# A change to a kernel

A Trainium2 kernel in Tile for eight cores. Each change is traced through the code before it is run; then its result is given, and at the end why.

## The inputs

From the reference program:

~~~python
kernel_name = 'mk_prb_d2_jaxref_r4_7aa8d6'
~~~

The reference program's inputs, by name, type and shape, before any split over the cores:

~~~text
L0_attn_x: bfloat16 [2, 2048, 256]
L0_attn_w_qkv: bfloat16 [256, 768]
L0_attn_w_out: bfloat16 [256, 256]
L0_ffn_w1: bfloat16 [1024, 256]
L0_ffn_b1: bfloat16 [1024]
L0_ffn_w2: bfloat16 [256, 1024]
L0_ffn_b2: bfloat16 [256]
L1_attn_time_mix_k: bfloat16 [256]
L1_attn_time_mix_v: bfloat16 [256]
L1_attn_time_mix_r: bfloat16 [256]
L1_attn_W_k: bfloat16 [256, 256]
L1_attn_W_v: bfloat16 [256, 256]
L1_attn_W_r: bfloat16 [256, 256]
L1_attn_W_o: bfloat16 [256, 256]
L1_attn_time_decay: bfloat16 [256]
L1_attn_time_first: bfloat16 [256]
L1_ffn_router: bfloat16 [256, 8]
L1_ffn_experts_gate: bfloat16 [8, 256, 128]
L1_ffn_experts_up: bfloat16 [8, 256, 128]
L1_ffn_experts_down: bfloat16 [8, 128, 256]
L1_ffn_shared_gate: bfloat16 [256, 256]
L1_ffn_shared_up: bfloat16 [256, 256]
L1_ffn_shared_down: bfloat16 [256, 256]
~~~

## The kernel

This version passes the check below.

~~~python
import numpy as np
import ml_dtypes
import concourse.bass as bass
import concourse.tile as tile
from concourse import mybir
F32 = mybir.dt.float32
BF = mybir.dt.bfloat16
I32 = mybir.dt.int32
ALU = mybir.AluOpType
ACTF = mybir.ActivationFunctionType
P = 128
NCH = 4
CH = 512
BLK = 128
HB = BLK + 1
SL = 130
GROUPS = [list(range(8))]
NEG = -1.0e30
def input_shard_spec():
    return {"L0_attn_x": ("core_a", None, None)}
def _tables():
    T, D = 2048, 16
    inv = 1.0 / (10000.0 ** (np.arange(0, D, 2, dtype=np.float32) / np.float32(D)))
    fr = np.outer(np.arange(T, dtype=np.float32), inv.astype(np.float32)).astype(np.float32)
    cos, sin = np.cos(fr).T, np.sin(fr).T
    c16 = np.repeat(cos, 2, axis=0)
    s16 = np.repeat(sin, 2, axis=0).copy()
    s16[0::2] *= -1.0
    tq = np.tile(np.concatenate([c16, s16], 0), (4, 1))
    tc_ = np.tile(c16, (8, 1))
    ts_ = np.tile(s16, (8, 1))
    return [np.ascontiguousarray(a).astype(ml_dtypes.bfloat16) for a in (tq, tc_, ts_)]
def kernel(tc, ins, outs):
    nc = tc.nc
    out = outs[0]
    V, S, G, PE, SY = nc.vector, nc.scalar, nc.gpsimd, nc.tensor, nc.sync
    pid = nc.partition_id()
    grp = pid // 4
    j = pid % 4
    tq_d, tc_d, ts_d = [nc.inline_tensor(a, name=n) for a, n in zip(_tables(), ("ropeq", "ropec", "ropes"))]
    ident_np = np.eye(P, dtype=np.float32).astype(ml_dtypes.bfloat16)
    tri_np = np.triu(np.ones((P, P), np.float32)).astype(ml_dtypes.bfloat16)
    cst_d = nc.inline_tensor(np.concatenate([ident_np, tri_np, np.ones((P, P), ml_dtypes.bfloat16) * ml_dtypes.bfloat16(1.0 / 256)], 1), name="cst")
    hm_np = np.ones((8, P, 4), np.float32)
    hm_np[0, :, 0] = 0.0
    hm_np[4, :, 0] = 0.0
    hm_d = nc.inline_tensor(hm_np, name="hmask")
    x = ins["L0_attn_x"][0]
    from contextlib import ExitStack
    ctx = ExitStack()
    with ctx:
        cp = ctx.enter_context(tc.sbuf_pool(name="const", bufs=1))
        wk = ctx.enter_context(tc.sbuf_pool(name="work", bufs=2))
        pp = ctx.enter_context(tc.sbuf_pool(name="probs", bufs=5))
        ps_s = ctx.enter_context(tc.psum_pool(name="ps_s", bufs=2))
        ps_pv = ctx.enter_context(tc.psum_pool(name="ps_pv", bufs=1))
        ps_mm = ctx.enter_context(tc.psum_pool(name="ps_mm", bufs=3))
        def mm_tile():
            return ps_mm.tile([P, 512], F32, name="mm")
        def tr_tile():
            t = ps_mm.tile([P, 1024], BF, name="trp", tag="mm")
            return t
        ET = mybir.EngineType
        ctx.enter_context(tc.manual_schedule(engines={ET.PE, ET.Activation, ET.DVE, ET.Pool, ET.SP}))
        def after(inst, dep):
            tc.add_manual_dep(inst.ins if hasattr(inst, "ins") else inst, (dep.ins if hasattr(dep, "ins") else dep).name,
                              mybir.DependencyInfo(mybir.DependencyClass.Sync, mybir.DependencyReason.DATA), reason="order")
        xo = cp.tile([P, 4, 256], BF, name="xo")
        for c in range(4):
            (SY if c == 0 else G).dma_start(out=xo[:, c, :], in_=x[bass.ds(j * BLK + CH * c, BLK), :])
        cst = cp.tile([P, 3 * P], BF, name="cst")
        SY.dma_start(out=cst[:], in_=cst_d[:, :])
        ident, tri, onesm = cst[:, 0:P], cst[:, P:2 * P], cst[:, 2 * P:3 * P]
        wqkv = ins["L0_attn_w_qkv"]
        wraw = cp.tile([P, 2, 3, 64], BF, name="wraw")
        for s in range(3):
            S.dma_start(out=wraw[:, :, s, :], in_=wqkv.rearrange("(k p) c -> p k c", p=P)[:, :, bass.ds(j * 64 + 256 * s, 64)])
        tq = cp.tile([P, 2048], BF, name="tq")
        tcos = cp.tile([P, 2048], BF, name="tcos")
        tsin = cp.tile([P, 2048], BF, name="tsin")
        def rope_load(c):
            for d, t in ((tq_d, tq), (tc_d, tcos), (ts_d, tsin)):
                SY.dma_start(out=t[:, CH * c:CH * (c + 1)], in_=d[:, CH * c:CH * (c + 1)])
        rope_load(0)
        w1n = cp.tile([P, 8, 256], BF, name="w1n")
        def mid_loads(dep):
            after(SY.dma_start(out=w1n[:], in_=ins["L0_ffn_w1"].rearrange("(n p) d -> p n d", p=P)), dep)
            rope_load(1)
        w2n = cp.tile([P, 2, 1024], BF, name="w2n")
        xh = cp.tile([4, 256], BF, name="xh")
        hm = cp.tile([P, 4], F32, name="hm")
        vecb = cp.tile([P, 24], BF, name="vecb")
        vec = cp.tile([P, 24], F32, name="vec")
        wn = cp.tile([P, 4, 2, 256], BF, name="wn")
        wout = cp.tile([P, 4, 256], BF, name="wout")
        gate = cp.tile([P, 2, 8, P], BF, name="gate")
        up = cp.tile([P, 2, 8, P], BF, name="up")
        down = cp.tile([P, 8, 256], BF, name="down")
        sgu = cp.tile([P, 2, 2, 256], BF, name="sgu")
        sdown = cp.tile([P, 2, 256], BF, name="sdown")
        rout = cp.tile([P, 2, 8], BF, name="rout")
        rout32 = cp.tile([P, 2, 8], F32, name="rout32")
        b1, b2 = vec[:, 0:8], vec[:, 8:10]
        mixv = [vec[:, 10 + 2 * i:12 + 2 * i] for i in range(3)]
        wdec, ufirst = vec[:, 16:18], vec[:, 18:20]
        def late_loads(dep):
            after(SY.dma_start(out=w2n[:], in_=ins["L0_ffn_w2"].rearrange("(n p) d -> p n d", p=P)), dep)
            rope_load(2)
            for i, n in enumerate(("W_k", "W_v", "W_r", "W_o")):
                SY.dma_start(out=wn[:, i, :, :], in_=ins["L1_attn_" + n].rearrange("(n p) d -> p n d", p=P))
            SY.dma_start(out=vecb[:, 0:8], in_=ins["L0_ffn_b1"].rearrange("(n p) -> p n", p=P))
            for i, n in enumerate(("L0_ffn_b2", "L1_attn_time_mix_k", "L1_attn_time_mix_v", "L1_attn_time_mix_r",
                                   "L1_attn_time_decay", "L1_attn_time_first")):
                SY.dma_start(out=vecb[:, 8 + 2 * i:10 + 2 * i], in_=ins[n].rearrange("(n p) -> p n", p=P))
            for hh in range(4):
                SY.dma_start(out=wout[32 * hh:32 * hh + 16, :, :],
                             in_=ins["L0_attn_w_out"].rearrange("(g r) c -> r g c", r=64)[16 * hh:16 * hh + 16, :, :])
            rope_load(3)
            SY.dma_start(out=xh[0:1, :], in_=x[bass.ds((j * BLK + 2047) % 2048, 1), :])
            for c in range(1, 4):
                SY.dma_start(out=xh[c:c + 1, :], in_=x[bass.ds(j * BLK + (CH * c - 1), 1), :])
            SY.dma_start(out=hm[:], in_=hm_d[bass.ds(pid, 1), :, :].rearrange("a p f -> (a p) f"))
            SY.dma_start(out=rout[:], in_=ins["L1_ffn_router"].rearrange("(k p) e -> p k e", p=P))
            for t, n in ((gate, "experts_gate"), (up, "experts_up")):
                for k in range(2):
                    SY.dma_start(out=t[:, k, :, :], in_=ins["L1_ffn_" + n][:, k * P:(k + 1) * P, :].rearrange("e p d -> p e d"))
            SY.dma_start(out=down[:], in_=ins["L1_ffn_experts_down"].rearrange("e p d -> p e d"))
            for i, n in enumerate(("shared_gate", "shared_up")):
                SY.dma_start(out=sgu[:, i, :, :], in_=ins["L1_ffn_" + n].rearrange("(k p) d -> p k d", p=P))
            SY.dma_start(out=sdown[:], in_=ins["L1_ffn_shared_down"].rearrange("(k p) d -> p k d", p=P))
        def rsqrt(vin, shape, pool, nm):
            hv = pool.tile(shape, F32, name=nm + "hv")
            ti = pool.tile(shape, I32, name=nm + "ti")
            y = pool.tile(shape, F32, name=nm + "y")
            a = pool.tile(shape, F32, name=nm + "a")
            V.tensor_scalar(hv[:], vin, 1.0, 1e-5, op0=ALU.mult, op1=ALU.add)
            V.tensor_scalar(ti[:], hv[:].bitcast(I32), 1, None, op0=ALU.logical_shift_right)
            V.tensor_scalar(y[:].bitcast(I32), ti[:], -1.0, float(0x5F3759DF), op0=ALU.mult, op1=ALU.add)
            V.tensor_scalar(hv[:], hv[:], -0.5, None, op0=ALU.mult)
            for _ in range(2):
                V.tensor_tensor(a[:], y[:], y[:], op=ALU.mult)
                V.tensor_tensor(a[:], a[:], hv[:], op=ALU.mult)
                V.scalar_tensor_tensor(y[:], a[:], 1.5, y[:], op0=ALU.add, op1=ALU.mult)
            return y
        wqk = cp.tile([P, 2, 3, 4, 32], BF, name="wqk")
        def wqk_prep():
            for k in range(2):
                q4 = wraw[:, k, 0, :].rearrange("p (h d) -> p h d", d=16)
                k4 = wraw[:, k, 1, :].rearrange("p (h d) -> p h d", d=16)
                for dst, lo, src, sw in ((0, 0, q4, 0), (0, 16, q4, 1), (1, 0, k4, 0), (1, 16, k4, 0), (2, 0, k4, 1), (2, 16, k4, 1)):
                    o = wqk[:, k, dst, :, lo:lo + 16]
                    if sw:
                        G.tensor_copy(o[:, :, 0:16:2], src[:, :, 1:16:2])
                        V.tensor_copy(o[:, :, 1:16:2], src[:, :, 0:16:2])
                    else:
                        (V if lo == 0 else G).tensor_copy(o, src)
        qT = cp.tile([P, 2048], BF, name="qT")
        kT = cp.tile([P, 2048], BF, name="kT")
        vv = cp.tile([P, 16, 4, 32], BF, name="vv")
        xs = [cp.tile([P, 2, P], BF, name=f"xs{c}") for c in range(4)]
        xg = [cp.tile([P, 8, 2, P], BF, name=f"xg{c}") for c in range(4)]
        xlast = cp.tile([P, 40, 2], BF, name="xlast")
        eps = cp.tile([P, 1], F32, name="eps")
        V.memset(eps[:], 1e-5)
        def ownln(c0, c1):
            n_ = c1 - c0
            st = wk.tile([P, n_, 6], F32, name=f"st{c0}", bufs=1)
            mv = wk.tile([P, n_, 2], F32, name=f"mv{c0}", bufs=1)
            for n in range(n_):
                V.bn_stats(st[:, n, :], xo[:, c0 + n, :])
            for n in range(n_):
                V.bn_aggr(mv[:, n, :], st[:, n, :])
            rs = wk.tile([P, n_], F32, name=f"rs{c0}", bufs=1)
            S.activation(rs[:], mv[:, :, 1], ACTF.Sqrt, bias=eps[:])
            V.reciprocal(rs[:], rs[:])
            xn = wk.tile([P, n_, 256], BF, name=f"xn{c0}", bufs=1)
            for n in range(n_):
                V.tensor_scalar(xn[:, n, :], xo[:, c0 + n, :], mv[:, n, 0:1], rs[:, n:n + 1], op0=ALU.subtract, op1=ALU.mult)
            for n in range(n_):
                tp = tr_tile()
                for m in range(2):
                    PE.transpose(tp[:, m * P:(m + 1) * P], xn[:, n, m * P:(m + 1) * P], ident)
                last = S.copy(xs[c0 + n][:], tp[:, 0:256].rearrange("p (m t) -> p m t", m=2))
            return last
        def xgather(c):
            with tc.collective(replica_groups=GROUPS, shared_outs=[xg[c][:]], sems=1) as cc:
                (sem,) = cc.sems
                inc = cc.remote_dma_broadcast_einops(xg[c][:], xs[c][:], remote_sem=sem, repeat="R p k t -> S p R k t")
                cc.wait_inc(sem, inc, acquire=[xg[c][:]])
        def xlast_copy(c):
            return G.tensor_copy(xlast[:, 8 + 8 * c:16 + 8 * c, :], xg[c][:, :, :, P - 1])
        def prep(c):
            tcols = slice(CH * c, CH * (c + 1))
            def xr(k):
                return xg[c][:, bass.ds(grp * 4, 4), k, :]
            def proj(w):
                pt = mm_tile()
                for k in range(2):
                    PE.matmul(pt[:], lhsT=wqk[:, k, w, :, :].rearrange("p h d -> p (h d)"), rhs=xr(k), start=(k == 0), stop=(k == 1))
                return pt
            V.tensor_tensor(qT[:, tcols], proj(0)[:], tq[:, tcols], op=ALU.mult)
            yield 0
            ka = wk.tile([P, CH], BF, name="ka", bufs=1)
            V.tensor_tensor(ka[:], proj(1)[:], tcos[:, tcols], op=ALU.mult)
            yield 0
            kb = wk.tile([P, CH], BF, name="kb", bufs=1)
            V.tensor_tensor(kb[:], proj(2)[:], tsin[:, tcols], op=ALU.mult)
            V.tensor_tensor(kT[:, tcols], ka[:], kb[:], op=ALU.add)
            yield 0
            pv = mm_tile()
            for n in range(4):
                for k in range(2):
                    PE.matmul(pv[:, n * 64:(n + 1) * 64], lhsT=xg[c][:, bass.ds(grp * 4 + n, 1), k, :].rearrange("p a t -> p (a t)"), rhs=wraw[:, k, 2, :],
                              start=(k == 0), stop=(k == 1))
            V.tensor_copy(vv[:, 4 * c:4 * c + 4, :, 0:16], pv[:, 0:256].rearrange("p (n h d) -> p n h d", n=4, h=4))
            yield 0
        osend = [cp.tile([P, 8, SL], BF, name=f"osend{i}") for i in range(2)]
        ohalo = cp.tile([P, 1], BF, name="ohalo")
        V.memset(ohalo[:], 0.0)
        recvs = [cp.tile([P, 8, SL], BF, name=f"recv{i}") for i in range(4)]
        pvts = {}
        def qk(c, kb, hp):
            r = kb - 4 * c
            qs = 128 * r if r > 0 else 0
            n = 512 - qs
            sc = ps_s.tile([P, 2, 512], F32, name="sc")
            for h2 in range(2):
                h = 2 * hp + h2
                PE.matmul(sc[:, h2, 0:n], lhsT=kT[32 * h:32 * h + 32, kb * P:(kb + 1) * P],
                          rhs=qT[32 * h:32 * h + 32, CH * c + qs:CH * (c + 1)], start=True, stop=True)
            pr = pp.tile([P, 2, 512], BF, name="pr")
            S.activation(pr[:, :, 0:n], sc[:, :, 0:n], ACTF.Exp, scale=0.25)
            if r >= 0:
                G.affine_select(out=pr[:, :, 0:P], in_=pr[:, :, 0:P], pattern=[[0, 2], [1, P]], compare_op=ALU.is_ge,
                                fill=0.0, base=0, channel_multiplier=-1)
            return pr
        def pv_mm(c, kb, prs):
            r = kb - 4 * c
            qs = 128 * r if r > 0 else 0
            n = 512 - qs
            if kb == 0:
                pvts[c] = ps_pv.tile([P, 512], F32, name="pvt")
            pvt = pvts[c]
            for hp in range(2):
                for h2 in range(2):
                    h = 2 * hp + h2
                    PE.matmul(pvt[32 * h:32 * h + 32, qs:512], lhsT=vv[:, kb, h, :], rhs=prs[hp][:, h2, 0:n],
                              start=(kb == 0), stop=(kb == 4 * c + 3), skip_group_check=True)
        def norm(c):
            pvt = pvts[c]
            ot = wk.tile([P, 16, 32], F32, name="ot", bufs=1)
            V.transpose(ot[:].rearrange("p b r -> p (b r)"), pvt[:])
            rc = wk.tile([P, 16], F32, name="rc")
            V.reciprocal(rc[:], ot[:, :, 16])
            V.tensor_tensor(on[:, :, 0:16], ot[:, :, 0:16], rc[:].unsqueeze(2).to_broadcast([P, 16, 16]), op=ALU.mult)
            yield 0
            ob = wk.tile([P, 512], BF, name="ob", bufs=1)
            V.transpose(ob[:], on[:].rearrange("p b r -> p (b r)"))
            os_ = osend[c % 2]
            own = os_[:, bass.ds(grp * 4, 4), :]
            V.tensor_copy(own[:, :, 1:HB], ob[:].rearrange("p (s t) -> p s t", s=4))
            V.tensor_copy(own[:, 1:4, 0:1], ob[:].rearrange("p (s t) -> p s t", s=4)[:, 0:3, P - 1:P])
            V.tensor_copy(own[:, 0:1, 0:1], ohalo[:].unsqueeze(1))
            V.tensor_copy(ohalo[:], ob[:, 511:512])
            rv = recvs[c]
            with tc.collective(replica_groups=GROUPS, shared_outs=[rv[:]], sems=1) as cc:
                (sem,) = cc.sems
                inc = cc.remote_dma_broadcast_einops(rv[:], os_[:], remote_sem=sem, rearrange="R p S t -> S p R t")
                cc.wait_inc(sem, inc, acquire=[rv[:]])
            yield 0
        w1T = cp.tile([P, 2, 1024], BF, name="w1T")
        w2T = cp.tile([P, 8, 256], BF, name="w2T")
        al1 = cp.tile([P, 8], F32, name="al1")
        wAB = cp.tile([P, 3, 2, 2, 256], BF, name="wAB")
        woT = cp.tile([P, 2, 256], BF, name="woT")
        woc = cp.tile([P, 4, 256], BF, name="woc")
        fb = cp.tile([P, 2, 4, HB], F32, name="fb")
        fbc = cp.tile([P, 2, 4, HB], F32, name="fbc")
        wdec_rep = cp.tile([P, 2, P], F32, name="wdec_rep")
        w128 = cp.tile([P, 2, 4], F32, name="w128")
        wcum = cp.tile([P, 2, P], F32, name="wcum")
        uwc = cp.tile([P, 8], F32, name="uwc")
        on = cp.tile([P, 16, 32], BF, name="on")
        al2 = cp.tile([P, 2], F32, name="al2")
        om = cp.tile([P, 6], F32, name="om")
        fbb = cp.tile([P, 2, 4, HB], BF, name="fbb")
        def memsets():
            for t in osend:
                V.memset(t[:], 0.0)
            V.memset(vv[:, :, :, 16:32], 1.0)
            V.memset(on[:, :, 16:32], 0.0)
            V.memset(xlast[:, 0:8, :], 0.0)
            V.memset(wout[:], 0.0)
            V.memset(zz[:], 0.0)
        sg1, sg2 = w1n, w2n
        def w1sign():
            V.tensor_reduce(al1[:], w1n[:], axis=mybir.AxisListType.X, op=ALU.add, apply_absolute_value=True)
            S.activation(sg1[:], w1n[:], ACTF.Sign)
        def wprep():
            for n in range(8):
                V.tensor_scalar(sg1[:, n, :], sg1[:, n, :], al1[:, n:n + 1], 1.0 / 256, op0=ALU.mult, op1=ALU.mult)
            yield 0
            for m in range(2):
                tp = tr_tile()
                for n in range(8):
                    PE.transpose(tp[:, n * P:(n + 1) * P], sg1[:, n, m * P:(m + 1) * P], ident)
                V.tensor_copy(w1T[:, m, :], tp[:])
                yield 0
            V.tensor_reduce(al2[:], w2n[:], axis=mybir.AxisListType.X, op=ALU.add, apply_absolute_value=True)
            S.activation(sg2[:], w2n[:], ACTF.Sign)
            yield 0
            for n in range(2):
                V.tensor_scalar(sg2[:, n, :], sg2[:, n, :], al2[:, n:n + 1], 1.0 / 1024, op0=ALU.mult, op1=ALU.mult)
            for n in range(2):
                tp = tr_tile()
                for kk in range(8):
                    PE.transpose(tp[:, kk * P:(kk + 1) * P], sg2[:, n, kk * P:(kk + 1) * P], ident)
                V.tensor_copy(w2T[:, :, n * P:(n + 1) * P], tp[:].rearrange("p (k d) -> p k d", k=8))
                yield 0
        def wprep2():
            V.tensor_copy(vec[:, 0:20], vecb[:, 0:20])
            V.tensor_scalar(om[:], vec[:, 10:16], -1.0, 1.0, op0=ALU.mult, op1=ALU.add)
            for i in range(4):
                tp = tr_tile()
                for m in range(2):
                    for n in range(2):
                        PE.transpose(tp[:, m * 256 + n * P:m * 256 + (n + 1) * P], wn[:, i, n, m * P:(m + 1) * P], ident)
                for m in range(2):
                    src = tp[:, m * 256:(m + 1) * 256]
                    if i == 3:
                        V.tensor_scalar(woT[:, m, :], src, 0.5 / (1.0 + 1e-9), None, op0=ALU.mult)
                    else:
                        V.tensor_scalar(wAB[:, i, 0, m, :], src, mixv[i][:, m:m + 1], None, op0=ALU.mult)
                        V.tensor_scalar(wAB[:, i, 1, m, :], src, om[:, 2 * i + m:2 * i + m + 1], None, op0=ALU.mult)
                yield 0
            rsum = wk.tile([P, 4], F32, name="rsum", bufs=1)
            V.tensor_reduce(rsum[:], wout[:], axis=mybir.AxisListType.X, op=ALU.add)
            V.tensor_scalar(rsum[:], rsum[:], 1.0 / 256, None, op0=ALU.mult)
            for g in range(4):
                V.tensor_scalar(woc[:, g, :], wout[:, g, :], rsum[:, g:g + 1], None, op0=ALU.subtract)
            yield 0
            for m in range(2):
                V.tensor_scalar(wdec_rep[:, m, :], zz[:], wdec[:, m:m + 1], None, op0=ALU.add)
                V.tensor_tensor_scan(wcum[:, m, :], wdec_rep[:, m, :], zz[:], 0.0, op0=ALU.add, op1=ALU.add)
            V.tensor_scalar(w128[:], wdec_rep[:, :, 0:4], 128.0, None, op0=ALU.mult)
            uw = wk.tile([P, 2], F32, name="uw", bufs=1)
            V.tensor_tensor(uw[:], wdec, ufirst, op=ALU.add)
            V.tensor_scalar(uwc[:, 0:2], uw[:], 30.0, None, op0=ALU.add)
            V.tensor_scalar(uwc[:, 2:4], uw[:], -30.0, None, op0=ALU.add)
            V.tensor_scalar(uwc[:, 4:6], uw[:], -0.5, None, op0=ALU.mult)
            V.tensor_scalar(uwc[:, 6:8], wdec, -1.0, None, op0=ALU.mult)
            V.tensor_copy(rout32[:], rout[:])
            V.tensor_scalar(sdown[:], sdown[:], 0.5, None, op0=ALU.mult)
            yield 0
        def ffn_in():
            for c in range(4):
                G.tensor_copy(xno[:, :, c, 1:HB], xs[c][:])
                G.tensor_copy(xno[:, :, c, 0:1], xlast[:, bass.ds(grp * 4 + (j + 3) % 4 + (j + 3) // 4 * 8 + 8 * c, 1), :].rearrange("p a k -> p k a"))
            yield 0
            for m in range(2):
                tp = tr_tile()
                for c in range(4):
                    PE.transpose(tp[:, c * P:(c + 1) * P], xo[:, c, m * P:(m + 1) * P], ident)
                PE.transpose(tp[:, 512:516], xh[:, m * P:(m + 1) * P], ident[0:4, 0:4])
                V.tensor_copy(xoT[:, m, :, 1:HB], tp[:, 0:512].rearrange("p (c t) -> p c t", c=4))
                V.tensor_copy(xoT[:, m, :, 0:1], tp[:, 512:516].unsqueeze(2))
                yield 0
        xno = wk.tile([P, 2, 4, HB], BF, name="xno", bufs=1)
        xoT = wk.tile([P, 2, 4, HB], BF, name="xoT", bufs=1)
        hg = wk.tile([P, 8, 2, 2 * HB], BF, name="hg", bufs=1)
        def ffn_hidden():
            for m in range(8):
                ph = ps_s.tile([P, 2, 512], F32, name="sc")
                for half in range(2):
                    for k in range(2):
                        PE.matmul(ph[:, half, 0:2 * HB], lhsT=w1T[:, k, m * P:(m + 1) * P],
                                  rhs=xno[:, k, 2 * half:2 * half + 2, :].rearrange("p c t -> p (c t)"), start=(k == 0), stop=(k == 1))
                S.activation(hg[:, m, :, :], ph[:, :, 0:2 * HB], ACTF.Gelu, bias=b1[:, m:m + 1])
        def ffn_out():
            for half in range(2):
                for n in range(2):
                    pf = mm_tile()
                    for k in range(8):
                        PE.matmul(pf[:, 0:2 * HB], lhsT=w2T[:, k, n * P:(n + 1) * P], rhs=hg[:, k, half, :], start=(k == 0), stop=(k == 7))
                    V.scalar_tensor_tensor(fb[:, n, 2 * half:2 * half + 2, :].rearrange("p c t -> p (c t)"), pf[:, 0:2 * HB], b2[:, n:n + 1],
                                           xoT[:, n, 2 * half:2 * half + 2, :].rearrange("p c t -> p (c t)"), op0=ALU.add, op1=ALU.add)
                    V.tensor_copy(fbb[:, n, 2 * half:2 * half + 2, :].rearrange("p c t -> p (c t)"), fb[:, n, 2 * half:2 * half + 2, :].rearrange("p c t -> p (c t)"))
                    yield 0
                pm = mm_tile()
                for n in range(2):
                    PE.matmul(pm[:, 0:2 * HB], lhsT=onesm, rhs=fbb[:, n, 2 * half:2 * half + 2, :].rearrange("p c t -> p (c t)"), start=(n == 0), stop=(n == 1))
                for n in range(2):
                    V.tensor_tensor(fbc[:, n, 2 * half:2 * half + 2, :].rearrange("p c t -> p (c t)"),
                                    fb[:, n, 2 * half:2 * half + 2, :].rearrange("p c t -> p (c t)"), pm[:, 0:2 * HB], op=ALU.subtract)
                yield 0
        pcar = cp.tile([P, 2, 1], F32, name="pcar")
        qcar = cp.tile([P, 2, 1], F32, name="qcar")
        zz = cp.tile([P, P], F32, name="zz")
        V.memset(pcar[:], NEG)
        V.memset(qcar[:], 0.0)
        ql = cp.tile([P, 2, P + 1], F32, name="ql")
        qa = cp.tile([P, 2, P + 1], F32, name="qa")
        V.memset(ql[:, :, 0:1], 0.0)
        V.memset(qa[:, :, 0:1], 1.0)
        def exchange(src, shape, nm):
            dst = wk.tile([P, 8] + shape, F32, name=nm)
            with tc.collective(replica_groups=GROUPS, shared_outs=[dst[:]], sems=1) as cc:
                (sem,) = cc.sems
                inc = cc.remote_dma_broadcast_einops(dst[:], src[:], remote_sem=sem, repeat="R p f -> S p R f")
                cc.wait_inc(sem, inc, acquire=[dst[:]])
            return dst
        def piece(c):
            rv = recvs[c]
            tail = c == 3
            own = [rv[:, bass.ds(grp * 4 + r, 1), :].rearrange("p a t -> p (a t)") for r in range(4)]
            pa = mm_tile()
            for n in range(2):
                for r in range(4):
                    PE.matmul(pa[:, n * 256:n * 256 + HB], lhsT=woc[:, r, n * P:(n + 1) * P], rhs=own[r][:, 0:HB], start=(r == 0), stop=(r == 3))
            xc = wk.tile([P, 2, HB], F32, name="xc")
            V.tensor_tensor(xc[:], pa[:].rearrange("p (n t) -> p n t", n=2)[:, :, 0:HB], fbc[:, :, c, :], op=ALU.add)
            sq = wk.tile([P, 2, HB], BF, name="sq")
            V.tensor_tensor(sq[:], xc[:], xc[:], op=ALU.mult)
            yield 1.3
            pvr = mm_tile()
            for n in range(2):
                PE.matmul(pvr[:, 0:1], lhsT=sq[:, n, 1:HB], rhs=onesm[:, 0:1], start=(n == 0), stop=(n == 1))
            for n in range(2):
                PE.matmul(pvr[:, 1:2], lhsT=sq[:, n, 0:1].to_broadcast([P, P]), rhs=onesm[:, 0:1], start=(n == 0), stop=(n == 1))
            rs = rsqrt(pvr[:, 0:2], [P, 2], wk, "l1")
            rsh = wk.tile([P, 2], BF, name="rsh")
            V.tensor_copy(rsh[:, 0:1], rs[:, 0:1])
            V.tensor_tensor(rsh[:, 1:2], rs[:, 0:1], rsh[:, 0:1], op=ALU.subtract)
            yield 2.6
            prs = mm_tile()
            for i in range(2):
                PE.matmul(prs[:, 0:P], lhsT=rsh[:, i:i + 1].to_broadcast([P, P]), rhs=ident, start=(i == 0), stop=(i == 1))
            rsb = prs[:, 0:P].unsqueeze(1).to_broadcast([P, 2, P])
            xb = wk.tile([P, 2, HB], BF, name="xn1b")
            V.tensor_tensor(xb[:, :, 1:HB], xc[:, :, 1:HB], rsb, op=ALU.mult)
            if c == 0:
                V.tensor_scalar(xb[:, :, 0], xc[:, :, 0], rs[:, 1:2], hm[:, 0:1], op0=ALU.mult, op1=ALU.mult)
            else:
                V.tensor_scalar(xb[:, :, 0], xc[:, :, 0], rs[:, 1:2], None, op0=ALU.mult)
            xnf = wk.tile([P, 2, P], F32, name="xn1f")
            V.tensor_tensor(xnf[:], xc[:, :, 1:HB], rsb, op=ALU.mult)
            yield 1.3
            pkv, pr3 = mm_tile(), mm_tile()
            for i in range(3):
                for e in range(2):
                    o = pr3[:, e * P:(e + 1) * P] if i == 2 else pkv[:, (2 * i + e) * P:(2 * i + e + 1) * P]
                    first = True
                    for m in range(2):
                        for ab in range(2):
                            PE.matmul(o, lhsT=wAB[:, i, ab, m, e * P:(e + 1) * P],
                                      rhs=xb[:, m, (1 - ab):(1 - ab) + P], start=first, stop=(m == 1 and ab == 1))
                            first = False
                if i == 0:
                    yield 0
                if i == 1:
                    kv = wk.tile([P, 2, 2, P], F32, name="kv")
                    V.tensor_copy(kv[:].rearrange("p a e t -> p (a e t)"), pkv[:])
                    kk, v_ = kv[:, 0], kv[:, 1]
                    pl = wk.tile([P, 2, P + 1], F32, name="pl")
                    for m in range(2):
                        V.tensor_tensor_scan(pl[:, m, 1:], wdec_rep[:, m, :], kk[:, m, :], NEG, op0=ALU.add, op1=ALU.max)
                    pe_ = wk.tile([P, 2], F32, name="pend")
                    V.tensor_copy(pe_[:], pl[:, :, P])
                    pall = exchange(pe_, [2], "pall")
                    yield 0
            for m in range(2):
                PE.matmul(pr3[:, 256:264], lhsT=xnf[:, m, :], rhs=rout32[:, m, :], start=(m == 0), stop=(m == 1))
            rt = wk.tile([P, 2, P], F32, name="rt")
            S.activation(rt[:], pr3[:, 0:256].rearrange("p (e t) -> p e t", e=2), ACTF.Tanh, scale=0.5)
            lg = wk.tile([P, 8], F32, name="lg")
            V.tensor_copy(lg[:], pr3[:, 256:264])
            kw = wk.tile([P, 2, P], F32, name="kw", bufs=1)
            for m in range(2):
                V.tensor_scalar(kw[:, m, :], kk[:, m, :], uwc[:, 6 + m:7 + m], None, op0=ALU.add)
            acts = wk.tile([P, 10, P], BF, name="acts")
            def gu(g, which):
                units = list(range(4 * g, min(4 * g + 4, 10)))
                pt = mm_tile()
                for ui, u in enumerate(units):
                    for k in range(2):
                        lt = (gate, up)[which][:, k, u, :] if u < 8 else sgu[:, which, k, (u - 8) * P:(u - 7) * P]
                        PE.matmul(pt[:, ui * P:(ui + 1) * P], lhsT=lt, rhs=xb[:, k, 1:HB], start=(k == 0), stop=(k == 1))
                return pt
            def gate_act(g, pg):
                w = 512 if g < 2 else 256
                th = wk.tile([P, 512], BF, name="th")
                S.activation(th[:, 0:w], pg[:, 0:w], ACTF.Tanh, scale=0.5)
                s1 = wk.tile([P, 512], BF, name="s1")
                V.scalar_tensor_tensor(s1[:, 0:w], th[:, 0:w], 1.0, pg[:, 0:w], op0=ALU.add, op1=ALU.mult)
                return s1
            def up_act(g, s1, pu):
                w = 512 if g < 2 else 256
                units = list(range(4 * g, min(4 * g + 4, 10)))
                V.tensor_tensor(acts[:, units[0]:units[0] + len(units), :].rearrange("p e t -> p (e t)"), s1[:, 0:w], pu[:, 0:w], op=ALU.mult)
            yield 0
            t8 = wk.tile([P, 8], F32, name="t8")
            V.max(t8[:], lg[:])
            nm = wk.tile([P, 1], F32, name="nm")
            V.tensor_scalar(nm[:], t8[:, 0:1], -1.0, None, op0=ALU.mult)
            pg = gu(0, 0)
            yield 0.5
            ex = wk.tile([P, 8], F32, name="ex")
            sm = wk.tile([P, 1], F32, name="sm")
            S.activation(ex[:], lg[:], ACTF.Exp, bias=nm[:], accum_out=sm[:])
            s1 = gate_act(0, pg)
            pu = gu(0, 1)
            yield 0.5
            chain = wk.tile([P, 2, 5], F32, name="pchain")
            V.tensor_copy(chain[:, :, 0:1], pcar[:])
            for m in range(2):
                V.tensor_tensor_scan(chain[:, m, 1:5], w128[:, m, :], pall[:, bass.ds(grp * 4, 4), m], chain[:, m, 0:1], op0=ALU.add, op1=ALU.max)
            V.tensor_copy(pl[:, :, 0:1], chain[:, :, bass.ds(j, 1)])
            for m in range(2):
                V.scalar_tensor_tensor(pl[:, m, 1:P], wcum[:, m, 0:P - 1], pl[:, m, 0:1], pl[:, m, 1:P], op0=ALU.add, op1=ALU.max)
            d2 = wk.tile([P, 2, P], F32, name="d2", bufs=1)
            V.tensor_tensor(d2[:], pl[:, :, 0:P], kw[:], op=ALU.subtract)
            ee = wk.tile([P, 3, 2, P], F32, name="ee", bufs=1)
            V.tensor_scalar(ee[:, 0], d2[:], 0.0, -30.0, op0=ALU.min, op1=ALU.max)
            V.tensor_scalar(ee[:, 1], d2[:], 0.0, 30.0, op0=ALU.max, op1=ALU.min)
            sp, sn, th1 = ee[:, 0], ee[:, 1], ee[:, 2]
            for m in range(2):
                V.tensor_scalar(th1[:, m, :], d2[:, m, :], uwc[:, m:m + 1], uwc[:, 2 + m:3 + m], op0=ALU.min, op1=ALU.max)
            V.tensor_copy(pcar[:], chain[:, :, 4:5])
            yield 1.6
            S.activation(ee[:, 0], ee[:, 0], ACTF.Exp)
            S.activation(ee[:, 1], ee[:, 1], ACTF.Exp, scale=-1.0)
            for m in range(2):
                S.activation(th1[:, m, :], th1[:, m, :], ACTF.Tanh, scale=0.5, bias=uwc[:, 4 + m:5 + m])
            up_act(0, s1, pu)
            pg = gu(1, 0)
            yield 0.9
            snv = wk.tile([P, 2, P], F32, name="snv", bufs=1)
            V.tensor_tensor(snv[:], sn, v_, op=ALU.mult)
            for m in range(2):
                V.tensor_tensor_scan(ql[:, m, 1:], sp[:, m, :], snv[:, m, :], 0.0, op0=ALU.mult, op1=ALU.add)
                V.tensor_tensor_scan(qa[:, m, 1:], sp[:, m, :], zz[:], 1.0, op0=ALU.mult, op1=ALU.add)
            qe = wk.tile([P, 4], F32, name="qe")
            V.tensor_copy(qe[:, 0:2], qa[:, :, P])
            V.tensor_copy(qe[:, 2:4], ql[:, :, P])
            qall = exchange(qe, [4], "qall")
            yield 0
            s1 = gate_act(1, pg)
            pu = gu(1, 1)
            yield 0
            gg = wk.tile([P, 2, P], F32, name="gg", bufs=1)
            V.tensor_tensor(gg[:], ql[:, :, 0:P], v_, op=ALU.subtract)
            V.scalar_tensor_tensor(gg[:], th1, 1.0, gg[:], op0=ALU.add, op1=ALU.mult)
            V.scalar_tensor_tensor(gg[:], gg[:], 0.5, v_, op0=ALU.mult, op1=ALU.add)
            V.scalar_tensor_tensor(gg[:], rt[:], 1.0, gg[:], op0=ALU.add, op1=ALU.mult)
            up_act(1, s1, pu)
            pg = gu(2, 0)
            yield 0
            V.reciprocal(sm[:], sm[:])
            cf = wk.tile([P, 8], F32, name="cf")
            V.scalar_tensor_tensor(cf[:], lg[:], t8[:, 1:2], ex[:], op0=ALU.is_ge, op1=ALU.mult)
            cfb = wk.tile([P, 8], BF, name="cfb")
            V.tensor_scalar(cfb[:], cf[:], sm[:], 0.5, op0=ALU.mult, op1=ALU.mult)
            hh = wk.tile([P, 2, P], F32, name="hh", bufs=1)
            V.scalar_tensor_tensor(hh[:], th1, 1.0, qa[:, :, 0:P], op0=ALU.add, op1=ALU.mult)
            V.scalar_tensor_tensor(hh[:], rt[:], 1.0, hh[:], op0=ALU.add, op1=ALU.mult)
            s1 = gate_act(2, pg)
            pu = gu(2, 1)
            yield 0.6
            cB = wk.tile([P, 8, P], BF, name="cB", bufs=1)
            for hf in range(2):
                pc = mm_tile()
                for e4 in range(4):
                    e = hf * 4 + e4
                    PE.matmul(pc[:, e4 * P:(e4 + 1) * P], lhsT=cfb[:, e:e + 1].to_broadcast([P, P]), rhs=ident, start=True, stop=True)
                (S.copy if tail else V.tensor_copy)(cB[:, 4 * hf:4 * hf + 4, :].rearrange("p e t -> p (e t)"), pc[:])
                (V if tail else G).tensor_tensor(acts[:, 4 * hf:4 * hf + 4, :], acts[:, 4 * hf:4 * hf + 4, :], cB[:, 4 * hf:4 * hf + 4, :], op=ALU.mult)
                if hf == 0:
                    up_act(2, s1, pu)
                yield 0
            qch = wk.tile([P, 2, 5], F32, name="qch")
            V.tensor_copy(qch[:, :, 0:1], qcar[:])
            for m in range(2):
                V.tensor_tensor_scan(qch[:, m, 1:5], qall[:, bass.ds(grp * 4, 4), m], qall[:, bass.ds(grp * 4, 4), 2 + m], qch[:, m, 0:1],
                                     op0=ALU.mult, op1=ALU.add)
            qi = wk.tile([P, 2, 1], F32, name="qi")
            V.tensor_scalar(qi[:], qch[:, :, bass.ds(j, 1)], 0.5, None, op0=ALU.mult)
            y = wk.tile([P, 2, P], BF, name="y")
            for m in range(2):
                V.scalar_tensor_tensor(y[:, m, :], hh[:, m, :], qi[:, m, :], gg[:, m, :], op0=ALU.mult, op1=ALU.add)
            V.tensor_copy(qcar[:], qch[:, :, 4:5])
            yield 0
            po = mm_tile()
            for r in range(4):
                PE.matmul(po[:, 0:256], lhsT=own[r][:, 1:HB], rhs=wout[:, r, :], start=(r == 0), stop=False, skip_group_check=True)
            for k in range(2):
                PE.matmul(po[:, k * P:(k + 1) * P], lhsT=fbb[:, k, c, 1:HB], rhs=ident, start=False, stop=False, skip_group_check=True)
            yield 0
            for e in range(8):
                PE.matmul(po[:, 0:256], lhsT=acts[:, e, :], rhs=down[:, e, :], start=False, stop=False, skip_group_check=True)
                if e == 3:
                    yield 0
            yield 0
            for k in range(2):
                PE.matmul(po[:, 0:256], lhsT=acts[:, 8 + k, :], rhs=sdown[:, k, :], start=False, stop=False, skip_group_check=True)
            for k in range(2):
                PE.matmul(po[:, 0:256], lhsT=y[:, k, :], rhs=woT[:, k, :], start=False, stop=(k == 1), skip_group_check=True)
            fo = wk.tile([P, 256], BF, name="fo")
            V.tensor_copy(fo[:], po[:, 0:256])
            fall = wk.tile([P, 8, 256], BF, name="fall")
            with tc.collective(replica_groups=GROUPS, shared_outs=[fall[:]], sems=1) as cc:
                (sem,) = cc.sems
                inc = cc.remote_dma_broadcast_einops(fall[:], fo[:], remote_sem=sem, repeat="R p f -> S p R f")
                cc.wait_inc(sem, inc, acquire=[fall[:]])
            for b in range(2):
                SY.dma_start(out=out[b, CH * c:CH * (c + 1), :].rearrange("(r p) f -> p r f", p=P), in_=fall[:, 4 * b:4 * b + 4, :])
            yield 0
        def run(*gens):
            for g in gens:
                for _ in g:
                    pass
        wz = cp.tile([P, 512], BF, name="wz")
        V.memset(wz[:], 0.0)
        pwz = ps_pv.tile([P, 512], F32, name="pvt")
        def warm(n):
            for _ in range(n):
                PE.matmul(pwz[:], lhsT=wz[:, 0:P], rhs=wz[:], start=True, stop=True, skip_group_check=True)
        warm(8)
        dep0 = ownln(0, 1)
        memsets()
        mid_loads(dep0)
        xgather(0)
        wqk_prep()
        warm(6)
        ownln(1, 4)
        for c in range(1, 4):
            xgather(c)
        run(prep(0))
        HALF = 0.95
        clock = [0.0]
        active = []
        def add(*gens):
            for g in gens:
                active.append([clock[0], g])
        def pump():
            for ent in active:
                if ent[0] <= clock[0] + 1e-6:
                    try:
                        d = next(ent[1])
                        ent[0] = clock[0] + HALF + d
                    except StopIteration:
                        active.remove(ent)
                        pump()
                    return
        def chain_(*gens):
            for g in gens:
                yield from g
        def start1():
            for c in range(4):
                dep = xlast_copy(c)
            late_loads(dep)
            w1sign()
            yield 0
        prev = None
        for c in range(4):
            if c == 0:
                add(chain_(prep(1)))
            elif c == 1:
                add(chain_(prep(2), prep(3), ffn_in()), chain_(wprep(), wprep2()))
            elif c == 2:
                for ent in list(active):
                    run(ent[1])
                active.clear()
                ffn_hidden()
                add(chain_(ffn_out(), piece(0)))
            else:
                add(chain_(piece(1), piece(2)))
            for kb in range(4 * c + 4):
                if (c, kb) == (0, 2):
                    run(start1())
                prs = [qk(c, kb, 0)]
                clock[0] += HALF
                pump()
                prs.append(qk(c, kb, 1))
                if prev is not None:
                    pv_mm(*prev)
                    if prev[0] != c:
                        run(norm(c - 1))
                prev = (c, kb, prs)
                clock[0] += HALF
                pump()
        pv_mm(*prev)
        run(norm(3))
        rest = [e[1] for e in active] + [piece(3)]
        while rest:
            for g in list(rest):
                try:
                    next(g)
                except StopIteration:
                    rest.remove(g)
~~~

## The check

Each version is built for the chip and then run in the instruction-level simulator with its race detector on. The run must end, and the outputs must be finite and agree with the reference within bounds. A version can fail by a data race, a semaphore race, a deadlock, NaN or inf, wrong values, a read of memory that it has not written, or a refusal by the build. The simulator fills memory that was never written with NaN and refuses most reads of bytes that still belong to an earlier tile. Tile gives a tile its slot at its first write; tiles of one tag take their slots in the order in which the code first writes them, while other ready work may be reordered; a deadlock over slots is found when the kernel is built. The race detector takes semaphore waits and drains, with what follows from them, as order. Queue order serves between TensorE's matmuls and transposes, except in the row-tile case below; on another engine it does not order a compute instruction's write after an earlier compute instruction's read, whatever the distance. It also counts as data races, when nothing orders them, two engines on one PSUM bank and 32-partition quadrant, reads included; two matmuls from different row tiles of one tiling mode into one bank and quadrant; and two Pool instructions in which different Q7 cores both read or both write the same 16 partitions, the cores being counted from each operand's start partition. A wait on an engine's compute instruction covers its earlier compute instructions. Most reads of SBUF or PSUM bytes last written under another tensor's name are refused, padding included.

## Change 1, to the kernel above

~~~diff
--- before.py
+++ after.py
@@ -217,7 +217,7 @@
         osend = [cp.tile([P, 8, SL], BF, name=f"osend{i}") for i in range(2)]
         ohalo = cp.tile([P, 1], BF, name="ohalo")
         V.memset(ohalo[:], 0.0)
-        recvs = [cp.tile([P, 8, SL], BF, name=f"recv{i}") for i in range(4)]
+        recvs = [cp.tile([P, 8, SL], BF, name=f"recv{i}") for i in range(3)]
         pvts = {}
         def qk(c, kb, hp):
             r = kb - 4 * c
@@ -262,7 +262,7 @@
             V.tensor_copy(own[:, 1:4, 0:1], ob[:].rearrange("p (s t) -> p s t", s=4)[:, 0:3, P - 1:P])
             V.tensor_copy(own[:, 0:1, 0:1], ohalo[:].unsqueeze(1))
             V.tensor_copy(ohalo[:], ob[:, 511:512])
-            rv = recvs[c]
+            rv = recvs[c % 3]
             with tc.collective(replica_groups=GROUPS, shared_outs=[rv[:]], sems=1) as cc:
                 (sem,) = cc.sems
                 inc = cc.remote_dma_broadcast_einops(rv[:], os_[:], remote_sem=sem, rearrange="R p S t -> S p R t")
@@ -318,7 +318,6 @@
                 V.tensor_copy(w2T[:, :, n * P:(n + 1) * P], tp[:].rearrange("p (k d) -> p k d", k=8))
                 yield 0
         def wprep2():
-            V.tensor_copy(vec[:, 0:20], vecb[:, 0:20])
             V.tensor_scalar(om[:], vec[:, 10:16], -1.0, 1.0, op0=ALU.mult, op1=ALU.add)
             for i in range(4):
                 tp = tr_tile()
@@ -353,6 +352,7 @@
             V.tensor_scalar(sdown[:], sdown[:], 0.5, None, op0=ALU.mult)
             yield 0
         def ffn_in():
+            V.tensor_copy(vec[:, 0:20], vecb[:, 0:20])
             for c in range(4):
                 G.tensor_copy(xno[:, :, c, 1:HB], xs[c][:])
                 G.tensor_copy(xno[:, :, c, 0:1], xlast[:, bass.ds(grp * 4 + (j + 3) % 4 + (j + 3) // 4 * 8 + 8 * c, 1), :].rearrange("p a k -> p k a"))
@@ -368,8 +368,8 @@
         xno = wk.tile([P, 2, 4, HB], BF, name="xno", bufs=1)
         xoT = wk.tile([P, 2, 4, HB], BF, name="xoT", bufs=1)
         hg = wk.tile([P, 8, 2, 2 * HB], BF, name="hg", bufs=1)
-        def ffn_hidden():
-            for m in range(8):
+        def ffn_hidden(m):
+            if True:
                 ph = ps_s.tile([P, 2, 512], F32, name="sc")
                 for half in range(2):
                     for k in range(2):
@@ -398,10 +398,11 @@
         zz = cp.tile([P, P], F32, name="zz")
         V.memset(pcar[:], NEG)
         V.memset(qcar[:], 0.0)
-        ql = cp.tile([P, 2, P + 1], F32, name="ql")
-        qa = cp.tile([P, 2, P + 1], F32, name="qa")
-        V.memset(ql[:, :, 0:1], 0.0)
-        V.memset(qa[:, :, 0:1], 1.0)
+        qls = [cp.tile([P, 2, P + 1], F32, name=f"ql{i}") for i in range(2)]
+        qas = [cp.tile([P, 2, P + 1], F32, name=f"qa{i}") for i in range(2)]
+        for i in range(2):
+            V.memset(qls[i][:, :, 0:1], 0.0)
+            V.memset(qas[i][:, :, 0:1], 1.0)
         def exchange(src, shape, nm):
             dst = wk.tile([P, 8] + shape, F32, name=nm)
             with tc.collective(replica_groups=GROUPS, shared_outs=[dst[:]], sems=1) as cc:
@@ -410,8 +411,9 @@
                 cc.wait_inc(sem, inc, acquire=[dst[:]])
             return dst
         def piece(c):
-            rv = recvs[c]
+            rv = recvs[c % 3]
             tail = c == 3
+            ql, qa = qls[c % 2], qas[c % 2]
             own = [rv[:, bass.ds(grp * 4 + r, 1), :].rearrange("p a t -> p (a t)") for r in range(4)]
             pa = mm_tile()
             for n in range(2):
@@ -445,8 +447,10 @@
             xnf = wk.tile([P, 2, P], F32, name="xn1f")
             V.tensor_tensor(xnf[:], xc[:, :, 1:HB], rsb, op=ALU.mult)
             yield 1.3
-            pkv, pr3 = mm_tile(), mm_tile()
+            pkv = mm_tile()
             for i in range(3):
+                if i == 2:
+                    pr3 = mm_tile()
                 for e in range(2):
                     o = pr3[:, e * P:(e + 1) * P] if i == 2 else pkv[:, (2 * i + e) * P:(2 * i + e + 1) * P]
                     first = True
@@ -519,7 +523,7 @@
                 V.scalar_tensor_tensor(pl[:, m, 1:P], wcum[:, m, 0:P - 1], pl[:, m, 0:1], pl[:, m, 1:P], op0=ALU.add, op1=ALU.max)
             d2 = wk.tile([P, 2, P], F32, name="d2", bufs=1)
             V.tensor_tensor(d2[:], pl[:, :, 0:P], kw[:], op=ALU.subtract)
-            ee = wk.tile([P, 3, 2, P], F32, name="ee", bufs=1)
+            ee = wk.tile([P, 3, 2, P], F32, name="ee")
             V.tensor_scalar(ee[:, 0], d2[:], 0.0, -30.0, op0=ALU.min, op1=ALU.max)
             V.tensor_scalar(ee[:, 1], d2[:], 0.0, 30.0, op0=ALU.max, op1=ALU.min)
             sp, sn, th1 = ee[:, 0], ee[:, 1], ee[:, 2]
@@ -547,7 +551,7 @@
             s1 = gate_act(1, pg)
             pu = gu(1, 1)
             yield 0
-            gg = wk.tile([P, 2, P], F32, name="gg", bufs=1)
+            gg = wk.tile([P, 2, P], F32, name="gg")
             V.tensor_tensor(gg[:], ql[:, :, 0:P], v_, op=ALU.subtract)
             V.scalar_tensor_tensor(gg[:], th1, 1.0, gg[:], op0=ALU.add, op1=ALU.mult)
             V.scalar_tensor_tensor(gg[:], gg[:], 0.5, v_, op0=ALU.mult, op1=ALU.add)
@@ -560,13 +564,13 @@
             V.scalar_tensor_tensor(cf[:], lg[:], t8[:, 1:2], ex[:], op0=ALU.is_ge, op1=ALU.mult)
             cfb = wk.tile([P, 8], BF, name="cfb")
             V.tensor_scalar(cfb[:], cf[:], sm[:], 0.5, op0=ALU.mult, op1=ALU.mult)
-            hh = wk.tile([P, 2, P], F32, name="hh", bufs=1)
+            hh = wk.tile([P, 2, P], F32, name="hh")
             V.scalar_tensor_tensor(hh[:], th1, 1.0, qa[:, :, 0:P], op0=ALU.add, op1=ALU.mult)
             V.scalar_tensor_tensor(hh[:], rt[:], 1.0, hh[:], op0=ALU.add, op1=ALU.mult)
             s1 = gate_act(2, pg)
             pu = gu(2, 1)
             yield 0.6
-            cB = wk.tile([P, 8, P], BF, name="cB", bufs=1)
+            cB = wk.tile([P, 8, P], BF, name="cB")
             for hf in range(2):
                 pc = mm_tile()
                 for e4 in range(4):
@@ -606,7 +610,7 @@
                 PE.matmul(po[:, 0:256], lhsT=y[:, k, :], rhs=woT[:, k, :], start=False, stop=(k == 1), skip_group_check=True)
             fo = wk.tile([P, 256], BF, name="fo")
             V.tensor_copy(fo[:], po[:, 0:256])
-            fall = wk.tile([P, 8, 256], BF, name="fall")
+            fall = wk.tile([P, 8, 256], BF, name="fall", bufs=1)
             with tc.collective(replica_groups=GROUPS, shared_outs=[fall[:]], sems=1) as cc:
                 (sem,) = cc.sems
                 inc = cc.remote_dma_broadcast_einops(fall[:], fo[:], remote_sem=sem, repeat="R p f -> S p R f")
@@ -635,65 +639,97 @@
         for c in range(1, 4):
             xgather(c)
         run(prep(0))
-        HALF = 0.95
+        HALF = 1.0
+        LAG = 4
         clock = [0.0]
         active = []
-        def add(*gens):
-            for g in gens:
-                active.append([clock[0], g])
-        def pump():
-            for ent in active:
-                if ent[0] <= clock[0] + 1e-6:
-                    try:
-                        d = next(ent[1])
-                        ent[0] = clock[0] + HALF + d
-                    except StopIteration:
-                        active.remove(ent)
-                        pump()
-                    return
-        def chain_(*gens):
-            for g in gens:
-                yield from g
+        class Filler:
+            def __init__(self, gen, lead=None):
+                self.gen, self.lead, self.at, self.n, self.done = gen, lead, clock[0], 0, False
+            def ready(self):
+                if self.at > clock[0] + 1e-6:
+                    return False
+                return self.lead is None or self.lead.done or (self.lead.n >= self.n + LAG and not getattr(self, "wait_all", False))
+            def step(self):
+                try:
+                    d = next(self.gen)
+                    self.at = clock[0] + HALF + d
+                    self.n += 1
+                except StopIteration:
+                    self.done = True
+                    active.remove(self)
+        def add(gen, lead=None):
+            f = Filler(gen, lead)
+            active.append(f)
+            return f
+        def pump(n=1):
+            got = 0
+            while got < n:
+                for f in active:
+                    if f.ready():
+                        f.step()
+                        if not f.done:
+                            got += 1
+                        break
+                else:
+                    return got
+            return got
+        def drain(fillers):
+            for f in fillers:
+                while not f.done:
+                    f.step()
+        def dummy(n=1):
+            for _ in range(n):
+                pt = mm_tile()
+                PE.matmul(pt[:], lhsT=wz[:, 0:P], rhs=wz[:], start=True, stop=True, skip_group_check=True)
         def start1():
             for c in range(4):
                 dep = xlast_copy(c)
             late_loads(dep)
-            w1sign()
-            yield 0
         prev = None
+        pcs = []
         for c in range(4):
             if c == 0:
-                add(chain_(prep(1)))
+                must = [add(prep(1))]
             elif c == 1:
-                add(chain_(prep(2), prep(3), ffn_in()), chain_(wprep(), wprep2()))
+                w1sign()
+                f1, f2, f3 = add(wprep()), add(prep(2)), add(ffn_in())
+                must = [f1, f2, f3]
             elif c == 2:
-                for ent in list(active):
-                    run(ent[1])
-                active.clear()
-                ffn_hidden()
-                add(chain_(ffn_out(), piece(0)))
+                must = [add(prep(3))]
+                w2 = add(wprep2())
+                for m in range(8):
+                    ffn_hidden(m)
+                    clock[0] += HALF
+                    pump(1)
+                fo_ = add(ffn_out())
+                drain([w2])
+                pcs.append(add(piece(0), fo_))
+                pcs[0].lead, pcs[0].wait_all = fo_, True
             else:
-                add(chain_(piece(1), piece(2)))
+                must = []
             for kb in range(4 * c + 4):
                 if (c, kb) == (0, 2):
-                    run(start1())
+                    start1()
                 prs = [qk(c, kb, 0)]
                 clock[0] += HALF
-                pump()
+                if not pump(1):
+                    dummy(1)
                 prs.append(qk(c, kb, 1))
                 if prev is not None:
                     pv_mm(*prev)
                     if prev[0] != c:
                         run(norm(c - 1))
+                        if c >= 2:
+                            pcs.append(add(piece(c - 1), pcs[-1]))
                 prev = (c, kb, prs)
                 clock[0] += HALF
-                pump()
+                if not pump(2):
+                    dummy(1)
+            drain(must)
         pv_mm(*prev)
         run(norm(3))
-        rest = [e[1] for e in active] + [piece(3)]
-        while rest:
-            for g in list(rest):
-                try:
-                    next(g)
-                except StopIteration:
-                    rest.remove(g)
+        pcs.append(add(piece(3), pcs[-1]))
+        while active:
+            clock[0] += HALF
+            pump(2)
~~~

### Trace

1. The diff, in order.
 - `recvs` goes from four tiles to three, and `norm` and `piece` index `c % 3`, so c=0 and c=3 share `recv0`.
 - The `vec` copy moves from `wprep2` to `ffn_in`.
 - `ffn_hidden(m)` is now called one m at a time (tag `sc`).
 - `ql`/`qa` become pairs indexed `c % 2`.
 - `pr3` is allocated at i=2 (tag `mm`, 3 banks).
 - `ee`, `gg`, `hh`, `cB` go to the default two buffers; `fall` goes to one.
 - The scheduler is replaced by `Filler` with `LAG = 4`, `drain` and `dummy` matmuls; `w1sign` moves to c=1; pieces now overlap.

2. Space. Growth per partition: recv −2080, ql/qa +2064, ee +3072, gg +1024, hh +1024, cB +2048, fall −4096, net +3056 bytes. The printed tiles give about 125.7 KB for const, 68 KB for work and 10.2 KB for probs, near 204,000 bytes. The Trainium skill's SBUF page puts usable space at about 208 KiB (212,992 bytes), leaving roughly 9 KB. PSUM stays at 2×2 + 1 + 3 = 8 banks.

3. `vec`. Is it written before every reader? The readers are `b1` in `ffn_hidden`, `b2` in `ffn_out`, and `wprep2`. `must = [f1, f2, f3]` includes `ffn_in` and `drain(must)` ends c=1; all readers are emitted in c=2. `vecb` is loaded by `late_loads` at (0,2). `w1sign` likewise precedes `wprep`, and `wprep` is drained before `ffn_hidden` reads `w1T`. Names resolve: `run` stays, and `chain_` has no remaining caller.

4. c=2 opening. The clock is 8 after c=0 and 24 after c=1. Eight `ffn_hidden` ticks run: prep(3) yields at 25..28 and finishes at 29, where `wprep2` takes step 1; 30..32 take steps 2..4, and `drain([w2])` finishes it. So `woc`, `wAB`, `wcum`, `w128`, `rout32` and `uwc` precede any piece. `xno` and `xoT` come from the drained `ffn_in`.

5. Segments of `piece` by yield: 1 pa; 2 pvr; 3 prs; 4 pkv opens; 5 kv, pall; 6 pr3, kw; 7 pg; 8 pu; 9 chain, d2, ee; 10 pg; 11 qall; 12 pu; 13 gg, pg; 14 hh, pu; 15 and 16 cB; 17 qch; 18 po opens, last read of `own`; 19; 20; 21 po closes, fall. Between segments one `mm` bank is held after 4, after 7 to 14 and after 18 to 20. Segment 15 needs a second, since `pc` is written before `up_act(2, ...)` reads `pu`.

6. Run by hand. Odd ticks pump 1, even ticks pump 2.
 - ffn_out takes 33..38 and finishes at 39, so piece 0 (P0) starts only then: s1 39, s2 42, s3 46, s4 49, s5 50, s6 51, s7 52, s8 54, s9 56.
 - P1, added at norm(1), gets s1 at 50 and s2 at 53.
 - In c=3 (ticks 57..88): P0 s10 59, s11 61, s12 62, s13 63, s14 64, s15 66, s16 67, s17 68, s18 69, s21 72.
 - P1: s3 57, s4 60, s5 62, s6 64, s7 65, s8 68, s9 70, s10 73, s12 76, s14 78, s15 80, s18 83, s21 86.
 - P2, added at norm(2): s1 60, s2 66, s3 72, s4 76, s5 78, s6 79, s7 80, s8 82, s9 84, s10 87.

7. Does `recv0` get overwritten before P0's last read? That read, `lhsT=own[r][:, 1:HB]`, is emitted at tick 69. norm(3) is emitted after tick 88, so the tracked order is read, then write. Peers' writes go through `shared_outs=[rv[:]]`, the same construct that guards reused exchange slots such as `pall`. P3 is added after norm(3) and reads the new bytes. `recv1` and `recv2` are each filled once.

8. Can the three `mm` banks run out, with po, pg/pu and pkv all held while a fourth is needed?
 - Tick 60: P0 pg, P1 pkv, then P2 pa makes 3, and pa is read by V in that segment.
 - Tick 66: P0 pu, P1 pg, P0 pc makes 3; `pu` and `pc` are both read by the end of that segment, before P2's pvr.
 - Ticks 69..72: P0 po and P1 pu, no P2 allocation until po closes at 72.
 - Tick 80: P1 pu, then pc, then P1's end; P2 pg follows.
 - Ticks 83..86: P1 po, P2 pu.
 - Dummies fall at 40, 41, 43..45, 47, 48, 55, 58, 74 and 88, with at most one other held.
 The tail has only P2 and P3: P2's segment 15 wants two and P3 one. No cycle over slots appears.

9. Work tags with two buffers: would P2 need a slot P0 still holds? kv lives s5..s13; P2 writes it at 78, P0 finished with it at 63. xb lives s3..s14; P2 at 72, P0 at 64. acts: P2 at 87, P0 closed at 72. s1: P2's at 82, P1's last read at 80. xc: P2 at 60, P0's last read at 46. Single-buffer kw: P1 at 64, P0's read at 56. d2 and snv live within one segment. `fall` with one buffer waits for the earlier `out` DMAs, which are queued earlier and depend on nothing later.

10. Carried state. `pcar` is written in s9 and `qcar` in s17; followers reach these after their lead (56, 70, 84 and 68, 82, tail), since `lead.n >= n + LAG`. `qls[0]` is rewritten by P2 s11 in the tail, after P0 ended, and the first columns of both pairs are memset. Tile derives semaphores from these accesses.

11. PSUM groups. `po` has its own bank, so interleaved pieces and dummies cannot clear its written-bits; the Trainium skill's PSUM page limits a first-matmul clear to its own bank and quadrants. `pr3` still starts its groups in the same order. Dummy operands `wz` are memset, bf16 and full-array, and nobody reads the result. `sc` allocations by `ffn_hidden` are eight, an even count, each freed after its Gelu.

12. Weighing. The riskiest new access is norm(3)'s broadcast into `recv0`; it is closed by P0's s18 at tick 69, well before norm(3), together with `shared_outs=[rv[:]]`. The `mm` count touches three but never four. No fault was followed to its end, so the forecast is that the run ends with matching outputs; the residue of risk lies in slot ordering.

Verdict before the run: it passes the check (chance of passing: 82 in 100).

### Result

The version passed the check.

## Why change 1 passed

A near version read memory that it had not written, or went out of bounds:

~~~text
concourse.bass_interp.WorkerFailure: Worker process crashed during simulation: 1 (exit code 1), 3 (exit code 1), 5 (exit code 1), 6 (exit code 1), 7 (exit code 1), 8 (exit code 1)
Worker 1 raised RuntimeError: Attempt to read data for sbuf tensor vec_143 (id: 17) accessed memory that's uninitialized
(The other workers' errors are in this exception's `raised`, and on stderr.)
~~~

From that version to this one:

~~~diff
--- before.py
+++ after.py
@@ -319,5 +319,4 @@
                 yield 0
         def wprep2():
-            V.tensor_copy(vec[:, 0:20], vecb[:, 0:20])
             V.tensor_scalar(om[:], vec[:, 10:16], -1.0, 1.0, op0=ALU.mult, op1=ALU.add)
             for i in range(4):
@@ -354,4 +353,5 @@
             yield 0
         def ffn_in():
+            V.tensor_copy(vec[:, 0:20], vecb[:, 0:20])
             for c in range(4):
                 G.tensor_copy(xno[:, :, c, 1:HB], xs[c][:])
~~~

The place most easily broken is `vec`, which holds `b1`, `b2`, the mix vectors, `wdec` and `ufirst`. Its only writer is `V.tensor_copy(vec[:, 0:20], vecb[:, 0:20])`.

The new schedule emits `ffn_hidden(m)` at the start of c=2, and that function reads `bias=b1[:, m:m + 1]`. In the same c=2 block `must = [add(prep(3))]` is added before `w2 = add(wprep2())`, and `pump(1)` steps the first ready filler. So the early `ffn_hidden` calls, m=0 certainly, are emitted while `wprep2` has not begun.

With the copy inside `wprep2`, as in the near version, the first Gelu reads `vec` unwritten. That fits its message: "sbuf tensor vec_143 ... accessed memory that's uninitialized". The message does not name the reading instruction, but by the code it is this Gelu, the first of the early `ffn_hidden` calls: every reader of `vec` outside `ffn_hidden` follows the copy, in `wprep2` itself or in `ffn_out`, whose first step comes after `drain([w2])`.

Here the copy is the first line of `ffn_in`. `must = [f1, f2, f3]` includes that generator, and `drain(must)` closes c=1, so the write is emitted before every reader. `vecb` itself is loaded by `late_loads` at (0, 2).

In the passing kernel before the change, `run(ent[1])` over all active entries finished `wprep2` before `ffn_hidden()`. The rule that decides the case, that most reads of unwritten bytes are refused, comes from the check and the message.

On a chip. No chip run of this version is shown, and a pass in the simulator leaves that open.

The trace in hindsight. The forecast was right. Step 3 decided it: it names `ffn_in`, `must` and `drain(must)`, the lines that put the copy ahead of `b1`.

Step 4 holds in "29, where `wprep2` takes step 1; 30..32 take steps 2..4". A finished generator does not count as a step, so `pump(1)` goes on: prep(3) yields at 24+1 to 24+4, that is 25 to 28, and `wprep2` takes its first step at 29; that much holds, and 30, 31, 32 give steps 2, 3, 4. So no number there fails.

Step 8 is false in its list of dummies, which leaves out c=0 and c=1. There prep(1) ends at tick 5 and `ffn_in` at tick 19, so `pump` returns 0 and dummies also fall at 5..8 and 19..24. No filler holds an `mm` bank at those ticks, so the count of at most three stands.

The space total in step 2 was formed only approximately, and the build's acceptance settles it. The pass also settles the three-bank `mm` count and the reuse of `recv0` for this checker.

To carry over. When a rescheduling splits a producer generator from its readers, find for each small constant tile the line that writes it and confirm that a drain or earlier emission puts it before the first reader, here a bias view of `vec`.
